# A change to a kernel

A Trainium2 kernel in raw Bass. Each change is traced through the code before it is run; then its result is given, and at the end why.

## The inputs

From the reference program:

~~~python
kernel_name = 'mk_lm_tower_d2_tok_ids4096_r4_d88e54'
~~~

The reference program's inputs, by name, type and shape:

~~~text
x: int32 [2, 1024]
L0_tok_W: float32 [1024, 4100]
L0_tok_b: float32 [1024]
L0_attn_w_down: float32 [128, 1024]
L0_attn_b_down: float32 [128]
L0_attn_w_up: float32 [1024, 128]
L0_attn_b_up: float32 [1024]
L0_attn_gate1: float32 []
L0_attn_hy_in_w: float32 [552, 128]
L0_attn_hy_conv_w: float32 [288, 1, 7]
L0_attn_hy_conv_b: float32 [288]
L0_attn_hy_dt_bias: float32 [4]
L0_attn_hy_A_log: float32 [4]
L0_attn_hy_D: float32 [4]
L0_attn_hy_fcD_w: float32 [4, 256]
L0_attn_hy_norm_w: float32 [256]
L0_attn_hy_out_w: float32 [128, 256]
L0_ffn_base_W: float32 [1024, 1024]
L0_ffn_router_W: float32 [8, 1024]
L0_ffn_lora_A: float32 [8, 1024, 16]
L0_ffn_lora_B: float32 [8, 16, 1024]
L1_attn_W_in: float32 [4096, 1024]
L1_attn_conv_w: float32 [2048, 4]
L1_attn_conv_b: float32 [2048]
L1_attn_Wx: float32 [96, 2048]
L1_attn_dt_ln_w: float32 [64]
L1_attn_b_ln_w: float32 [16]
L1_attn_c_ln_w: float32 [16]
L1_attn_Wdt: float32 [2048, 64]
L1_attn_dt_bias: float32 [2048]
L1_attn_A: float32 [2048, 16]
L1_attn_D_param: float32 [2048]
L1_attn_W_out: float32 [1024, 2048]
L1_ffn_ternary: int8 [1024, 1024]
L1_ffn_scales: float32 [8192]
~~~

## The kernel

This version passes the check below. Parts that the changes do not touch are left out, as marked.

~~~python
import concourse.bass as bass
from concourse import mybir
from contextlib import ExitStack
P = 128
FP = mybir.dt.float32
I32 = mybir.dt.int32
U32 = mybir.dt.uint32
ALU = mybir.AluOpType
ACT = mybir.ActivationFunctionType
HID = 1024
TOK = 2048
ROW = 1024
KT = HID // P
BANK = 512
LN_EPS = 1e-5
ORDER = 4
VOC1 = HID + 1
DIN = 256
DST = 16
TAP_NOW, TAP_BEFORE = 6, 5
EXPERTS, RANK = 8, 16
ER = EXPERTS * RANK
LORA_SCALE = 2.0
CHUNKS = 4
HALF = 256
LN_EXP = "natural_log_exp_and_others"
C_ROW0 = 32
class Steps:
    def __init__(self, engine, sem):
        self.engine, self.sem, self.at, self.reg = engine, sem, 0, None
    def value(self):
        return self.at if self.reg is None else self.reg + self.at
    def link(self, instruction):
        self.mark(instruction)
        self.wait()
    def mark(self, instruction):
        instruction.then_inc(self.sem, 1)
        self.at += 1
    def wait(self):
        self.engine.wait_ge(self.sem, self.value())
def apart(engine, sem):
    engine.sem_inc(sem, 1)
def identity(nc, pool, tile, sem):
    nc.gpsimd.memset(tile, 0.0).then_inc(sem, 1)
    pool.wait_ge(sem, 1)
    nc.gpsimd.affine_select(out=tile, in_=tile, compare_op=ALU.not_equal, fill=1.0, base=0,
                            pattern=[[-1, P]], channel_multiplier=1).then_inc(sem, 1)
def layer0(nc, a, h_dram):
    with ExitStack() as ctx:
        def sb(name, shape, dt=FP):
            return ctx.enter_context(nc.sbuf_tensor(name, shape, dt))
        def sem(name):
            return ctx.enter_context(nc.semaphore(name))
# ... lines 54 to 79 left out
        H = sb("l0_H", [P, 2, 4, HID])
        X = sb("l0_X", [P, 2, HID])
# ... lines 82 to 95 left out
        BC = Bs
# ... lines 97 to 110 left out
        ps = ctx.enter_context(nc.psum_tensor("l0_ps", [P, 8, BANK], FP))
        s_const = sem("l0_const")
# ... lines 113 to 166 left out
        def group(q, last):
            return q // 2, q % 2, (4 + q) % 8 if q < 4 or last else (5, 0)[q % 2]
        def rows(c, tt):
            return h_dram[bass.ds(c * HALF + ((tt // 2) * ROW + (tt % 2) * P), P), :]
        block = ctx.enter_context(nc.Block())
        @block.sync
        def _(sp_):
            sp_.wait_ge(s_xi0, 1)
            for k in range(ORDER):
                back = ORDER - 1 - k
                for b in range(2):
                    r0 = 8 * b
                    if back == 0:
                        sp_.dma_start(xi[r0:r0 + 8, k, :], a["x"][b, :].rearrange("(j p) -> j p", p=P)).then_inc(s_xi, 16)
                    else:
                        sp_.dma_start(xi[r0:r0 + 1, k, back:P], a["x"][b:b + 1, 0:P - back]).then_inc(s_xi, 16)
                        sp_.dma_start(xi[r0 + 1:r0 + 8, k, :],
                                      a["x"][b, P - back:ROW - back].rearrange("(j p) -> j p", p=P)).then_inc(s_xi, 16)
            sp_.dma_start(tok_b[:], a["tok_b"].partition_broadcast(P)).then_inc(s_w, 16)
            sp_.dma_start(up_b[:], a["up_b"].partition_broadcast(P)).then_inc(s_w, 16)
            for dst, name in ((in_z, "in_z"), (in_x, "in_x"), (in_bc, "in_bc"), (in_dt, "in_dt"),
                              (w_fc, "w_fc"), (w_out, "w_hout"), (col, "col"), (conv_x, "conv_x"),
                              (conv_bc, "conv_bc")):
                sp_.dma_start(dst[:], a[name]).then_inc(s_w, 16)
            sp_.wait_ge(s_emb[0], 16 * ORDER)
            sp_.dma_start(w_down[:], a["w_down"]).then_inc(s_wdown, 16)
            sp_.wait_ge(s_emb[1], 16 * ORDER * 2)
            for dst, name in ((w_up, "w_up"), (w_lora, "w_lora"), (w_lora_b, "w_lora_b"), (w_base, "w_base")):
                sp_.dma_start(dst[:], a[name]).then_inc(s_wbig, 16)
            for c in range(CHUNKS):
                for tt in range(4):
                    sp_.wait_ge(s_h2, c * 8 + 2 * tt + 2)
                    sp_.dma_start(rows(c, tt), H[:, c % 2, tt, :]).then_inc(s_store[tt], 16)
            for tt in range(4):
                sp_.wait_ge(s_store[tt], 16 * CHUNKS)
        @block.gpsimd
        def _(pool):
            nc.gpsimd.memset(xi[:], HID).then_inc(s_xi0, 1)
            identity(nc, pool, ident[:], s_const)
            nc.gpsimd.memset(ones[:], 1.0).then_inc(s_const, 1)
            nc.gpsimd.memset(eps[:], LN_EPS).then_inc(s_const, 1)
            nc.gpsimd.iota(iota_i[:], pattern=[[1, EXPERTS]], base=0, channel_multiplier=0).then_inc(s_const, 1)
            pool.wait_ge(s_const, 5)
            nc.gpsimd.tensor_copy(iota[:], iota_i[:]).then_inc(s_const, 1)
            pool.wait_ge(s_idx, 1)
            def gather(c, tt):
                pool.wait_ge(s_emb_free, c * 4 + (tt + 1))
                nc.gpsimd.tensor_copy(idx_now[:, tt, :], idx[:, c * 2 + 8 * (tt // 2) + tt % 2, :]).then_inc(s_now, 1)
                pool.wait_ge(s_now, c * 4 + (tt + 1))
                for k in range(ORDER):
                    nc.gpsimd.indirect_dma_start(
                        out=emb[:, tt % 2, k, :], out_offset=None, in_=a["tok_W"],
                        in_offset=bass.IndirectOffsetOnAxis(ap=idx_now[:, tt, k:k + 1], axis=0))\
                        .then_inc(s_emb[tt % 2], 16)
            def up_base(c, tt):
                h = H[:, c % 2, tt, :]
                if c == 0 and tt == 0:
                    pool.wait_ge(s_w, 16 * 11)
                pool.wait_ge(s_x, c * 8 + (tt + 1))
                nc.gpsimd.tensor_tensor(h, h, X[:, tt % 2, :], ALU.add).then_inc(s_hx, 1)
                pool.wait_ge(s_hx, c * 4 + (tt + 1))
                nc.gpsimd.tensor_tensor(h, h, up_b[:], ALU.add).then_inc(s_hb, 1)
            for n in range(4 * CHUNKS + 2):
                if n < 4 * CHUNKS:
                    gather(n // 4, n % 4)
                if n >= 2:
                    up_base((n - 2) // 4, (n - 2) % 4)
# ... lines 234 to 241 left out
            def transposes(tt, base):
                pe.wait_ge(s_x, base + tt + 1)
                for h in range(2):
                    for q in range(4):
                        k = 4 * h + q
                        ins = nc.tensor.transpose(ps[:, 2 * tt + h, P * q:P * q + P],
                                                  X[:, tt % 2, P * k:P * k + P], ident[:])
                    ins.then_inc(s_xt, 1)
            def product(out, parts):
                for n, (lhsT, rhs) in enumerate(parts):
                    ins = nc.tensor.matmul(out, lhsT, rhs, start=(n == 0), stop=(n == len(parts) - 1))
                return ins
            def mixture(q, last=False):
                tt, h, bank = group(q, last)
                product(ps[:, bank, :], [(xTb[:, k, P * tt:P * tt + P], w_base[:, k, BANK * h:BANK * h + BANK])
                                         for k in range(KT)]
                        + [(midT[:, tt, :], w_lora_b[:, BANK * h:BANK * h + BANK])]).then_inc(s_base, 1)
# ... lines 259 to 337 left out
        def _(act):
# ... lines 339 to 343 left out
            def inverse_std(tt, base):
                act.wait_ge(s_var, base + tt + 1)
                step.link(nc.scalar.activation(lnv[:, tt:tt + 1], mv[:, tt, 1:2], ACT.Ln, bias=eps[:]))
                nc.scalar.activation(rstd[:, tt:tt + 1], lnv[:, tt:tt + 1], ACT.Exp, scale=-0.5).then_inc(s_rstd, 1)
            def transposed(tt, base, xT):
                for h in range(2):
                    act.wait_ge(s_xt, base + (2 * tt + h + 1))
                    nc.scalar.activation(xT[:, 4 * h:4 * h + 4, P * tt:P * tt + P],
                                         ps[:, 2 * tt + h, :].rearrange("p (k t) -> p k t", t=P), ACT.Copy)\
                        .then_inc(s_xT, 1)
            def embedded(c):
                inverse_std(0, c * 8)
                for tt in range(1, 4):
                    inverse_std(tt, c * 8)
                    transposed(tt - 1, c * 16, xTa)
                transposed(3, c * 16, xTa)
            nc.scalar.preload_act_table_set(LN_EXP)
            embedded(0)
            for c in range(CHUNKS):
                act.wait_ge(s_down, c + 1)
                nc.scalar.activation(xm[:], ps[:, 4, :], ACT.Gelu, bias=b_down).then_inc(s_xm, 1)
                for r in range(2):
# ... lines 366 to 393 left out
                    act.wait_ge(s_ho, n)
                    nc.scalar.activation(hout[:, r, :], ps[:, 6, :], ACT.Copy).then_inc(s_hout, 1)
                for tt in range(4):
                    inverse_std(tt, c * 8 + 4)
                for tt in range(4):
                    transposed(tt, c * 16 + 8, xTb)
                for tt in range(4):
                    act.wait_ge(s_gap, c * 4 + (tt + 1))
                    nc.scalar.activation(r2[:, tt, 1:2], r2[:, tt, 0:1], ACT.Exp).then_inc(s_e2, 1)
                for tt in range(4):
                    act.wait_ge(s_midt, c * 4 + (tt + 1))
                    nc.scalar.activation(midT[:, tt, :], ps[:, 2 * tt + 1, 0:P], ACT.Copy).then_inc(s_midT, 1)
                if c < CHUNKS - 1:
                    embedded(c + 1)
        @block.vector
        def _(dve):
# ... lines 410 to 417 left out
            nc.vector.tensor_copy(idx[:].rearrange("p g k -> p k g"),
                                  ps[:, 0, 0:16 * ORDER].rearrange("p (k g) -> p k g", g=16)).then_inc(s_idx, 1)
            dve.wait_ge(s_const, 6)
            dve.wait_ge(s_w, 16 * 11)
            dve.wait_ge(s_alpha, 1)
            step.link(ts_(alpha[:, 1:2], alpha[:, 0:1], -1.0, 1.0, ALU.mult, ALU.add))
            def mean_var(tt, src):
                for h in range(2):
                    ins = nc.vector.bn_stats(stats[:, tt, h, :], src[:, tt, BANK * h:BANK * h + BANK])
                step.link(ins)
                apart(dve, s_apart_dve)
                nc.vector.bn_aggr(mv[:, tt, :], stats[:, tt, :, :]).then_inc(s_var, 1)
            def normalise(tt, base, src):
                if base + tt >= 2:
                    dve.wait_ge(s_xt, 2 * (base + tt - 1))
                dve.wait_ge(s_rstd, base + tt + 1)
                ts_(X[:, tt % 2, :], src[:, tt, :], mv[:, tt, 0:1], rstd[:, tt:tt + 1], ALU.subtract, ALU.mult)\
                    .then_inc(s_x, 1)
# ... lines 436 to 448 left out
            def mixed(c, q):
                tt, h, bank = group(q, c == CHUNKS - 1)
                half = H[:, c % 2, tt, BANK * h:BANK * h + BANK]
                dve.wait_ge(s_base, c * 8 + q + 1)
                tt_(half, ps[:, bank, :], half, ALU.add).then_inc(s_h2, 1)
            for tt in range(4):
                embed(0, tt)
            for c in range(CHUNKS):
                h = H[:, c % 2]
                for r in range(2):
# ... lines 459 to 463 left out
                    for t in range(2):
                        stt(cv[:, t, :], ps[:, 2 + t, HALF:BANK], conv_x[:, t, TAP_NOW:TAP_NOW + 1], cv[:, t, :],
                            ALU.mult, ALU.add).then_inc(s_cv, 1)
                    dve.wait_ge(s_in, n * 4 - 2)
                    n_bc = C_ROW0 + DST
                    step.link(ts_(cvb[:], ps[0:n_bc, 4, 0:HALF], conv_bc[:, TAP_BEFORE:TAP_BEFORE + 1], None, ALU.mult))
                    stt(cvb[:], ps[0:n_bc, 4, HALF:BANK], conv_bc[:, TAP_NOW:TAP_NOW + 1], cvb[:],
                        ALU.mult, ALU.add).then_inc(s_cv, 1)
                    dve.wait_ge(s_bcs, n * 2)
                    tt_(BC[:], Bs[:], Cs[:], ALU.mult).then_inc(s_bcp, 1)
                    dve.wait_ge(s_sp, n)
                    for t in range(2):
# ... lines 476 to 490 left out
                    dve.wait_ge(s_zs, n)
                    tt_(yz[:], yq[:], zs[:], ALU.mult).then_inc(s_yz, 1)
                    if c:
                        mixed(c - 1, 4 + 2 * r)
# ... lines 495 to 502 left out
                step.link(stt(hmix, xm[:], alpha[:, 0:1], hmix, ALU.mult, ALU.add))
                tt_(hmix, hmix, xm[:], ALU.add).then_inc(s_hmix, 1)
                for tt in range(4):
                    dve.wait_ge(s_up, c * 4 + (tt + 1))
                    dve.wait_ge(s_hb, c * 4 + (tt + 1))
                    tile_h = h[:, tt, :].rearrange("p (h n) -> p h n", h=2)
                    tt_(tile_h, ps[:, 2 * tt:2 * tt + 2, :], tile_h, ALU.add).then_inc(s_h1, 1)
                    dve.wait_ge(s_h1, c * 4 + (tt + 1))
                    mean_var(tt, h)
# ... lines 512 to 540 left out
FR = mybir.dt.float32r
DI = 2048
DT = DI // P
NS = 16
DT_RANK = 64
B_ROW, C_ROW, SSM = 64, 96, 112
TAPS = 4
RMS_EPS = 1e-6
UNITS = TOK // BANK
COLS = TAPS + 3 + NS
CONV_B, DT_B, D_P, A_0 = TAPS, TAPS + 1, TAPS + 2, TAPS + 3
HB, DL, YB, UB, GB = 0, 4, 5, 6, 7
SX = 6
OUT_ORDER = (2, 3, 0, 1)
OVER_H = 24
REP = 5
FOLDED = (0, 2, 4)
CONV_AT = (4, 5, 6)
DELTA_AT = 3
PROJECT_AT = (0, 8, 8, 10, 12, 14, 16, 16, 16)
ORDER_Y = (1, 0, 3, 2, 5, 4, 6, 7)
def layer1(nc, a, h_dram, y_dram, out):
    with ExitStack() as ctx:
        def sb(name, shape, dt=FP):
            return ctx.enter_context(nc.sbuf_tensor(name, shape, dt))
        def sem(name):
            return ctx.enter_context(nc.semaphore("l1_" + name))
        ident = sb("l1_ident", [P, P])
        identr = sb("l1_identr", [P, P], FR)
        block1 = sb("l1_block1", [SSM, SSM])
        eps5 = sb("l1_eps5", [P, 1])
        eps6 = sb("l1_eps6", [P, 1])
        rlen = sb("l1_rlen", [SSM, 1])
        cols = sb("l1_cols", [P, DT, COLS])
        ln_w = sb("l1_ln_w", [SSM, 1])
        w_dt = sb("l1_w_dt", [DT_RANK, P])
        state = sb("l1_state", [P, DT, NS])
        halo = sb("l1_halo", [P, DT, TAPS - 1])
        ssm = sb("l1_ssm", [SSM, BANK])
# ... lines 580 to 592 left out
        ps = ctx.enter_context(nc.psum_tensor("l1_ps", [P, 8, BANK], FP))
        slab_at = -(-nc.sbuf_base // 32) * 32
        slab = sb("l1_slab", [P, 20 * HID + 16])
        def at(name, offset, shape, dt=FP, base=slab_at):
            return nc.alloc_sbuf_tensor_at("l1_" + name, shape, dt, offset=base + offset)
        KB = 1024
        rep = at("rep", 0, [P, 2 * NS, BANK])
        dBu = at("dBu", 64 * KB, [P, 2, 4, BANK])
        H = at("H", 48 * KB, [P, 4, HID])
# ... lines 602 to 619 left out
        delta, du = s3[:, 0:2, :], s3[:, 2:4, :]
        def column(j, n):
            return cols[:, bass.ds(j, 1), n:n + 1].rearrange("p a n -> p (a n)")
        def tile(t, j):
            return t[:, bass.ds(j, 1), :].rearrange("p a n -> p (a n)")
        def acc_bank(K):
            return UB if K else YB
        def slice3(t, j):
            return t[bass.ds(j, 1), :, :].rearrange("a p n -> p (a n)")
        s_const = sem("const")
# ... lines 630 to 663 left out
        s_spl = sem("spl_s")
        s_delta = sem("delta")
        s_du = sem("du")
        s_dBu = sem("dBu_s")
        s_dA = sem("dA")
        s_scan = sem("scan")
        s_g = sem("g_s")
        s_gs = sem("g_sum")
        s_sum = sem("sum")
        s_yt = sem("yt")
        s_y = sem("y")
        s_ys = [sem(f"ys{n}") for n in range(2)]
        s_fin = [sem(f"fin{n}") for n in range(2)]
# ... lines 677 to 690 left out
        def rows(dram, K, t):
            return dram[K * BANK + t * P:K * BANK + (t + 1) * P, :]
        def norms_before(K):
            return 4 * (min(K + 2, UNITS) + K)
        def tiles(engine, body, first, last):
            for j in range(first):
                body(j, j % 2, j, False)
            with engine.Fori(0, (last - first) // 2) as jj:
                for par in range(2):
                    body(jj * 2 + (first + par), (first + par) % 2, first, False)
            for j in range(last, DT):
                body(j, j % 2, first, j == DT - 1)
        @block.sync
        def _(sp):
            for dst, name in ((cols, "cols"), (ln_w, "ln_w")):
                sp.dma_start(dst[:], a[name]).then_inc(s_w, 16)
            def norm_loads(K, before, tiles_=range(4)):
                for t in tiles_:
                    if t >= 2:
                        sp.wait_ge(s_xt, 2 * (before + t - 1))
                    sp.dma_start(Hn[:, t % 2, :], rows(h_dram, K, t)).then_inc(s_hn[t % 2], 16)
            def w_u(K, i):
                sp.dma_start(ring[:, 0, :], slice3(a["w_in"], i)).then_inc(s_winu, 16)
            def w_g(K, i):
                sp.dma_start(ring[:, 1, :], slice3(a["w_in"], i + DT)).then_inc(s_wing, 16)
# ... lines 716 to 726 left out
            for K in range(UNITS):
# ... lines 728 to 734 left out
                sp.dma_start(w_dt[:], a["w_dt"][1, :, :]).then_inc(s_wdt, 16)
                def tile_transfers(j, par, early, last, K=K, more=more):
                    m = K * DT + j
                    if early >= 1:
                        sp.wait_ge(s_y, m)
                        sp.dma_start(slice3(y_dram, m - 1), tile(u, j - 1)).then_inc(s_ys[1 - par], 16)
                    if last is not True and not (isinstance(j, int) and j >= DT - 2):
                        sp.wait_ge(s_dl, m + 2)
# ... lines 743 to 749 left out
                sp.wait_ge(s_y, K * DT + DT)
                sp.dma_start(slice3(y_dram, K * DT + DT - 1), tile(u, DT - 1)).then_inc(s_ys[1], 16)
                for j in range(DT):
                    sp.wait_ge(s_ys[j % 2], 16 * (K * (DT // 2) + j // 2 + 1))
# ... lines 754 to 760 left out
                def tern_loads(k, K=K):
                    if k >= 2:
                        sp.wait_ge(s_wf, K * KT + k - 1)
                    sp.dma_start(tern[:, k % 2, :].bitcast(I32), a["tern"][k, :, :]).then_inc(s_tern[k % 2], 16)
                    sp.dma_start(srow[:, k % 2, :], a["scales"][k, :].partition_broadcast(P)).then_inc(s_tern[k % 2], 16)
# ... lines 766 to 780 left out
            sp.wait_ge(s_out, UNITS * 64)
        @block.gpsimd
        def _(pool):
            identity(nc, pool, ident[:], s_const)
            nc.gpsimd.memset(eps5[:], LN_EPS).then_inc(s_const, 1)
            nc.gpsimd.memset(eps6[:], RMS_EPS).then_inc(s_const, 1)
            nc.gpsimd.memset(block1[:], 0.0).then_inc(s_const, 1)
            pool.wait_ge(s_const, 5)
            for r0, r1, n in ((0, DT_RANK, DT_RANK), (B_ROW, C_ROW, NS), (C_ROW, SSM, NS)):
                nc.gpsimd.memset(block1[r0:r1, r0:r1], 1.0).then_inc(s_const, 1)
                nc.gpsimd.memset(rlen[r0:r1, :], 1.0 / n).then_inc(s_const, 1)
            for K in range(UNITS):
                pool.wait_ge(s_sg, K * DT + DT + 1)
                pool.wait_ge(s_u, K * DT + DT + 1)
                pool.wait_ge(s_repa, K * NS + NS // 2)
                pool.wait_ge(s_repd, K * NS + NS // 2)
                def gated(j, K=K):
                    pool.wait_ge(s_yt, K * DT + j + 2)
                    nc.gpsimd.tensor_tensor(tile(u, j), tile(u, j), tile(sg, j), ALU.mult).then_inc(s_y, 1)
                def fold(j, n, K=K):
                    p = FOLDED[n]
                    pool.wait_ge(s_g, (K * DT + j) * 8 + (p + 3))
                    nc.gpsimd.tensor_tensor(g[:, p % 4, 0, :], g[:, p % 4, 0, :], g[:, p % 4, 1, :], ALU.add)\
                        .then_inc(s_gs, 1)
                def states(j, par, early, last, K=K, gated=gated):
                    m = K * DT + j
                    pool.wait_ge(s_delta, m + 1)
                    nc.gpsimd.tensor_tensor(du[:, par, :], delta[:, par, :], tile(u, j), ALU.mult).then_inc(s_du, 1)
                    pool.wait_ge(s_du, m + 1)
                    for q in range(4):
                        if q == 0 and early >= 1:
                            fold(j - 1, 2)
                        if q >= 2:
                            fold(j, q - 2)
                        pool.wait_ge(s_scan, m * NS + (q * 4 + 4))
                        nc.gpsimd.tensor_tensor(dBu[:, q % 2, :, :], du[:, par, :].unsqueeze(1).to_broadcast([P, 4, BANK]),
                                                rep[:, 4 * q:4 * q + 4, :], ALU.mult).then_inc(s_dBu, 1)
                        if q == 1 and early >= 1:
                            gated(j - 1)
                tiles(pool, states, 2, 16)
                fold(DT - 1, 2)
                gated(DT - 1)
        @block.tensor
        def _(pe):
            pe.sem_inc(s_sum, 8)
            pe.wait_ge(s_const, 11)
            def transposes(t, src, x_done):
                pe.wait_ge(s_x, x_done)
                for h in range(2):
                    for q in range(4):
                        k = 4 * h + q
                        ins = nc.tensor.transpose(ps[:, 2 * t + h, P * q:P * q + P],
                                                  src[:, t % 2, P * k:P * k + P], ident[:])
                    ins.then_inc(s_xt, 1)
            def product(out_, parts):
                for n, (lhsT, rhs) in enumerate(parts):
                    ins = nc.tensor.matmul(out_, lhsT, rhs, start=(n == 0), stop=(n == len(parts) - 1))
                return ins
# ... lines 839 to 851 left out
            def dt_product(K, j):
                m = K * DT + j
                pe.wait_ge(s_wdt, m * 16 + 16)
                if not (K == 0 and isinstance(j, int) and j == 0):
                    pe.wait_ge(s_delta, m)
                product(ps[:, DL, :], [(w_dt[:], ssm[0:DT_RANK, :])]).then_inc(s_dl, 1)
# ... lines 858 to 870 left out
            def dt_b_c(K):
                w = w_x if K else w_x0
                pe.wait_ge(s_wx, K * 16 + 16)
                pe.wait_ge(s_u, K * DT + DT + 1)
                product(ps[0:SSM, SX, :], [(w[:, j, :], u[:, j, :]) for j in range(DT)]).then_inc(s_ssm, 1)
            def mean_squares(K):
                pe.wait_ge(s_sqr, K + 1)
                product(ps[0:SSM, SX + 1, :], [(block1[:], sqr[:])]).then_inc(s_ms, 1)
            dt_b_c(0)
            mean_squares(0)
            for K in range(UNITS):
# ... lines 882 to 885 left out
                for n in range(2 * NS):
                    if n >= 3:
                        s = s_repa if n % 2 else s_repd
                        pe.wait_ge(s, K * NS + (n - 3) // 2 + 1)
                    row = (B_ROW if n < NS else C_ROW) + n % NS
                    pick = identr[0:SSM, row:row + 1].to_broadcast([SSM, P])
                    product(ps[:, REP + n % 3, :], [(pick, sh[:]), (pick, sl[:])]).then_inc(s_bp, 1)
                pe.wait_ge(s_repa, K * NS + NS)
                pe.wait_ge(s_repd, K * NS + NS)
                def y_sums(j, par, early, last, K=K, more=more):
                    m = K * DT + j
                    for at_, p in enumerate(ORDER_Y):
# ... lines 898 to 906 left out
                        else:
                            pe.wait_ge(s_g, m * 8 + (p + 3))
                        for n in range(1 if p in FOLDED else 2):
                            ins = nc.tensor.matmul(ps[:, YB, :], ident[:], g[:, p % 4, n, :],
# ... lines 911 to 916 left out
                def split_products(parts, w, first, last, free=None):
                    for t in range(4):
                        if free:
                            free(t)
                        xh_, xl_ = parts(t)
                        for n, (l, r) in enumerate(((xh_, 0), (xh_, 1), (xl_, 0))):
                            for h in range(2):
                                ins = nc.tensor.matmul(ps[:, 2 * t + h, :], l, w[r][:, BANK * h:BANK * h + BANK],
                                                       start=(first and n == 0), stop=(last and n == 2))
                    return ins
                def scan_banks_free(t, K=K, more=more):
                    if t == YB // 2:
                        pe.wait_ge(s_yt, K * DT + DT + 1)
                    if t == UB // 2 and more:
                        pe.wait_ge(s_u, (K + 2) * DT + 1)
                        pe.wait_ge(s_sg, (K + 2) * DT + 1)
                for j in range(DT):
                    pe.wait_ge(s_lo, K * DT + j + 1)
                    split_products(lambda t: (yh[:, j % 2, P * t:P * t + P], yl[:, j % 2, P * t:P * t + P]),
                                   (wh[:, j % 2, :], wl[:, j % 2, :]), j == 0, j == DT - 1,
                                   scan_banks_free if j == 0 else None).then_inc(s_po, 1)
                if more:
                    pe.wait_ge(s_h3, K * 4 + 1)
# ... lines 940 to 959 left out
                for k in range(KT):
                    pe.wait_ge(s_fl, K * KT + k + 1)
                    split_products(lambda t: (xh[:, k, P * t:P * t + P], xl[:, k, P * t:P * t + P]),
                                   (wh[:, k % 2, :], wl[:, k % 2, :]), k == 0, k == KT - 1).then_inc(s_pf, 1)
                pe.wait_ge(s_h4, K * 4 + (2 if more else 4))
        @block.scalar
        def _(act):
            act.wait_ge(s_const, 11)
            act.wait_ge(s_w, 16 * 2)
            act.sem_inc(s_up, 1)
            act.sem_inc(s_sg, 1)
            act.sem_inc(s_u, 1)
            step = Steps(act, s_act)
            nc.scalar.activation(identr[:], ident[:], ACT.Copy)
            def inverse_std(t, done):
                act.wait_ge(s_var, done)
                step.link(nc.scalar.activation(lnv[:, t:t + 1], mv[:, t, 1:2], ACT.Ln, bias=eps5[:]))
                nc.scalar.activation(rstd[:, t:t + 1], lnv[:, t:t + 1], ACT.Exp, scale=-0.5).then_inc(s_rstd, 1)
            def transposed(t, dst, done):
                for h in range(2):
                    act.wait_ge(s_xt, done + 2 * t + h + 1)
                    nc.scalar.activation(dst[:, 4 * h:4 * h + 4, P * t:P * t + P],
                                         ps[:, 2 * t + h, :].rearrange("p (k t) -> p k t", t=P), ACT.Copy)\
                        .then_inc(s_xT, 1)
            def softplus(K, j, par, part):
                if part == 0:
                    act.wait_ge(s_dl, K * DT + j + 1)
                    step.mark(nc.scalar.activation(delta[:, par, :], ps[:, DL, :], ACT.Relu, bias=column(j, DT_B)))
                elif part == 1:
                    step.link(nc.scalar.activation(spl[:], ps[:, DL, :], ACT.Abs, bias=column(j, DT_B)))
                elif part == 2:
                    step.link(nc.scalar.activation(spl[:], spl[:], ACT.Exp, scale=-1.0))
                else:
                    nc.scalar.activation(ps[:, DL, :], spl[:], ACT.Ln, bias=1.0).then_inc(s_spl, 1)
            def take_u(K, i):
                m = K * DT + i
                act.wait_ge(s_pu, m + 1)
                act.wait_ge(s_conv, m)
                act.wait_ge(s_u, m + 1)
                step.mark(nc.scalar.activation(up[:, TAPS - 1:], ps[:, UB, :], ACT.Copy))
                if K % 2:
                    step.link(nc.scalar.activation(up[:, 0:TAPS - 1], tile(halo, i), ACT.Copy))
                else:
                    step.link(nc.scalar.activation(tile(halo, i), ps[:, UB, BANK - TAPS + 1:BANK], ACT.Copy))
                nc.scalar.activation(ps[:, acc_bank(K), :], ps[:, UB, :], ACT.Copy, scale=column(i, TAPS - 1))\
                    .then_inc(s_up, 1)
            def silu_gate(K, i):
                m = K * DT + i
                act.wait_ge(s_pg, m + 1)
                if K:
                    act.wait_ge(s_y, m - DT + 1)
                nc.scalar.activation(tile(sg, i), ps[:, GB, :], ACT.Silu).then_inc(s_sg, 1)
            def silu_u(K, i, par=0, half=0):
                m = K * DT + i
                act.wait_ge(s_conv, m + 1)
                if K:
                    act.wait_ge(s_ys[par], ((K - 1) * (DT // 2) + half + 1) * 16)
                nc.scalar.activation(tile(u, i), ps[:, acc_bank(K), :], ACT.Silu, bias=column(i, CONV_B)).then_inc(s_u, 1)
            nc.scalar.preload_act_table_set(LN_EXP)
            for t in range(4):
                inverse_std(t, t + 1)
                transposed(t, xh, 0)
            def high_weights(i, slot):
                act.wait_ge((s_winu, s_wing)[slot], 16 * i + 16)
                nc.scalar.activation(wh[:, slot, :], ring[:, slot, :], ACT.Copy).then_inc(s_wh[slot], 1)
            def project_0(i, more):
                take_u(0, i)
                if more:
                    high_weights(i + 1, 0)
                silu_gate(0, i)
                if more:
                    high_weights(i + 1, 1)
                silu_u(0, i)
# ... lines 1033 to 1045 left out
            def inverse_rms(K):
                act.wait_ge(s_ssm, K + 1)
                nc.scalar.activation(sqr[:], ps[0:SSM, SX, :], ACT.Square).then_inc(s_sqr, 1)
                act.wait_ge(s_ms, K + 1)
                step.link(nc.scalar.activation(rr[:], ps[0:SSM, SX + 1, :], ACT.Ln, scale=rlen[:], bias=eps6[0:SSM, :]))
                nc.scalar.activation(rr[:], rr[:], ACT.Exp, scale=-0.5).then_inc(s_rr, 1)
            inverse_rms(0)
            for K in range(UNITS):
                more = K + 1 < UNITS
                act.wait_ge(s_ssmn, K + 1)
                if K:
                    act.wait_ge(s_fl, K * KT)
                nc.scalar.activation(sh[:], ssm[:], ACT.Copy).then_inc(s_sh, 1)
                for part in range(4):
                    softplus(K, 0, 0, part)
                for n in range(0, 2 * NS, 2):
                    act.wait_ge(s_bp, K * 2 * NS + n + 1)
                    if K and n == OVER_H:
                        act.wait_ge(s_out, K * 64)
                    nc.scalar.activation(rep[:, n, :], ps[:, REP + n % 3, :], ACT.Copy).then_inc(s_repa, 1)
                def decays(j, par, half, early, last, K=K, more=more):
                    m = K * DT + j
                    act.wait_ge(s_delta, m + 1)
                    for n in range(NS):
                        if n % 2 == 0:
                            act.wait_ge(s_g, m * 8 + (n // 2 + 1))
                        nc.scalar.activation(ps[:, HB + n % 4, :], delta[:, par, :], ACT.Exp, scale=column(j, A_0 + n))\
                            .then_inc(s_dA, 1)
                        if n == 3 and more and early >= 2:
                            silu_u(K + 1, j - 2, par, half - 1)
                            silu_gate(K + 1, j - 2)
                            nc.scalar.preload_act_table_set(LN_EXP)
                        if 3 <= n < 7 and not last:
                            softplus(K, j + 1, 1 - par, n - 3)
                        if n == 8 and more and early >= 1:
                            take_u(K + 1, j - 1)
# ... lines 1082 to 1093 left out
                def high(j, K=K):
                    act.wait_ge(s_fin[j % 2], K * 256 + (j // 2) * 32 + 32)
                    if j >= 2:
                        act.wait_ge(s_po, K * DT + j - 1)
                    elif K:
                        act.wait_ge(s_pf, K * KT)
                    nc.scalar.activation(yh[:, j % 2, :], yr[:, j % 2, :], ACT.Copy)
                    nc.scalar.activation(wh[:, j % 2, :], wr[:, j % 4, :], ACT.Copy).then_inc(s_hi, 1)
                if more:
                    silu_u(K + 1, DT - 2, 0, DT // 2 - 1)
                    silu_gate(K + 1, DT - 2)
                    take_u(K + 1, DT - 1)
                high(0)
                high(1)
                if more:
                    silu_gate(K + 1, DT - 1)
                    silu_u(K + 1, DT - 1, 1, DT // 2 - 1)
                nc.scalar.preload_act_table_set(LN_EXP)
# ... lines 1112 to 1131 left out
                for k in range(KT):
                    act.wait_ge(s_wf, K * KT + k + 1)
                    if k >= 2:
                        act.wait_ge(s_pf, K * KT + k - 1)
                    nc.scalar.activation(wh[:, k % 2, :], ring[:, k % 2, :], ACT.Copy).then_inc(s_fh, 1)
        @block.vector
        def _(dve):
            dve.sem_inc(s_scan, 8)
            dve.sem_inc(s_g, 2)
            dve.sem_inc(s_yt, 1)
            dve.wait_ge(s_const, 11)
            dve.wait_ge(s_w, 16 * 2)
            step = Steps(dve, s_dve)
            tt_, ts_, stt = nc.vector.tensor_tensor, nc.vector.tensor_scalar, nc.vector.scalar_tensor_tensor
            def mean_var(t, src):
                for h in range(2):
                    ins = nc.vector.bn_stats(stats[:, t, h, :], src[:, BANK * h:BANK * h + BANK])
                step.link(ins)
                nc.vector.bn_aggr(mv[:, t, :], stats[:, t, :, :]).then_inc(s_var, 1)
            def project_norm(K, v0, tiles_=range(4)):
                for t in tiles_:
                    dve.wait_ge(s_hn[t % 2], K * 32 + (t // 2) * 16 + 16)
                    mean_var(t, Hn[:, t % 2, :])
                    dve.wait_ge(s_rstd, v0 + t + 1)
                    ts_(Hn[:, t % 2, :], Hn[:, t % 2, :], mv[:, t, 0:1], rstd[:, t:t + 1], ALU.subtract, ALU.mult)\
                        .then_inc(s_x, 1)
            def normalise_dt_b_c(K):
                dve.wait_ge(s_sqr, K + 1)
                ts_(raw[:], ps[0:SSM, SX, :], ln_w[:], None, ALU.mult).then_inc(s_raw, 1)
                dve.wait_ge(s_raw, K + 1)
                dve.wait_ge(s_rr, K + 1)
                tt_(ssm[:], raw[:], rr[:], ALU.mult).then_inc(s_ssmn, 1)
            def no_past(K):
                nc.vector.memset(up[:, 0:TAPS - 1], 0.0).then_inc(s_edge, 1)
                dve.wait_ge(s_edge, K // 2 + 1)
            def conv(K, i, part):
                m = K * DT + i
                acc = ps[:, acc_bank(K), :]
                if part == 0:
                    dve.wait_ge(s_up, m + 2)
                else:
                    step.wait()
                tap = stt(acc, up[:, part:part + BANK], column(i, part), acc, ALU.mult, ALU.add)
                if part < TAPS - 2:
                    step.mark(tap)
                else:
                    tap.then_inc(s_conv, 1)
            def make_delta(K, j, par):
                dve.wait_ge(s_spl, K * DT + j + 1)
                tt_(delta[:, par, :], ps[:, DL, :], delta[:, par, :], ALU.add).then_inc(s_delta, 1)
            def finish_y(K, j):
                m = K * DT + j
                dve.wait_ge(s_sum, m * 8 + 16)
                stt(tile(u, j), tile(u, j), column(j, D_P), ps[:, YB, :], ALU.mult, ALU.add).then_inc(s_yt, 1)
            def low(dst, src, high, sem_):
                tt_(dst, src, high.bitcast(FP), ALU.subtract).then_inc(sem_, 1)
            def low_ssm(K):
                dve.wait_ge(s_sh, K + 1)
                low(sl[:], ssm[:], sh[:], s_sl)
            def low_tiles(x0, ts=range(4)):
                for t in ts:
                    for h in range(2):
                        dve.wait_ge(s_xT, x0 + 2 * t + h + 1)
                        part = lambda x: x[:, 4 * h:4 * h + 4, P * t:P * t + P]
                        low(part(xl), ps[:, 2 * t + h, :].rearrange("p (k t) -> p k t", t=P), part(xh), s_xl)
            def low_weights(i, slot):
                dve.wait_ge(s_wh[slot], i + 1)
                low(wl[:, slot, :], ring[:, slot, :], wh[:, slot, :], s_wl[slot])
# ... lines 1200 to 1216 left out
            for K in range(UNITS):
# ... lines 1218 to 1222 left out
                for n in range(1, 2 * NS, 2):
                    dve.wait_ge(s_bp, K * 2 * NS + n + 1)
                    if K and n == OVER_H + 1:
                        dve.wait_ge(s_out, K * 64)
                    nc.vector.tensor_copy(rep[:, n, :], ps[:, REP + n % 3, :]).then_inc(s_repd, 1)
                dve.wait_ge(s_repa, K * NS + NS)
                if more and K % 2:
                    no_past(K + 1)
                def scan_tile(j, par, early, last, K=K, more=more, hf=hf):
                    m = K * DT + j
                    def scan(n):
                        dve.wait_ge(s_dA, m * NS + (n + 1))
                        if n % 4 == 0:
                            dve.wait_ge(s_dBu, m * 4 + (n // 4 + 1))
                        init = state[:, bass.ds(j, 1), n:n + 1].rearrange("p a n -> p (a n)") if hf else 0.0
                        nc.vector.tensor_tensor_scan(ps[:, HB + n % 4, :], ps[:, HB + n % 4, :],
                                                     dBu[:, (n // 4) % 2, n % 4, :], init, ALU.mult, ALU.add)\
                            .then_inc(s_scan, 1)
                    for p in range(8):
                        scan(2 * p)
                        scan(2 * p + 1)
                        if p == 1 and early >= 1:
                            finish_y(K, j - 1)
                        if p in CONV_AT and more and early >= 1:
                            conv(K + 1, j - 1, CONV_AT.index(p))
                        if p == DELTA_AT and not last:
                            make_delta(K, j + 1, 1 - par)
                        dve.wait_ge(s_sum, m * 8 + (ORDER_Y.index((p + 4) % 8) + 1 + (8 if p >= 4 else 0)))
                        dve.wait_ge(s_scan, m * NS + (2 * p + 2 + 8))
                        h2 = ps[:, HB + 2 * (p % 2):HB + 2 * (p % 2) + 2, :]
                        if hf == 0:
                            nc.vector.tensor_copy(state[:, bass.ds(j, 1), 2 * p:2 * p + 2],
                                                  h2[:, :, BANK - 1:BANK].rearrange("p n a -> p a n"))
                        tt_(g[:, p % 4, :, :], h2, rep[:, NS + 2 * p:NS + 2 * p + 2, :], ALU.mult).then_inc(s_g, 1)
                for j in range(4):
                    scan_tile(j, j % 2, j, False)
                at_, pairs = step.at, 5
                per = 2 * (TAPS - 2) if more else 0
                with dve.Fori(0, pairs) as jj:
# ... lines 1262 to 1280 left out
                for t in (3, 0, 1, 2):
                    Ht = H[:, t, :].rearrange("p (h n) -> p h n", h=2)
                    tt_(Ht, ps[:, 2 * t:2 * t + 2, :], Ht, ALU.add).then_inc(s_h3, 1)
                v0 = norms_before(K)
                x0 = 2 * v0
# ... lines 1286 to 1303 left out
                for k in range(KT):
                    dve.wait_ge(s_tern[k % 2], K * 128 + (k // 2) * 32 + 32)
                    if k >= 2:
                        dve.wait_ge(s_fl, K * KT + k - 1)
                    tt_(ring[:, k % 2, :], tern[:, k % 2, :], srow[:, k % 2, :], ALU.mult).then_inc(s_wf, 1)
                    dve.wait_ge(s_fh, K * KT + k + 1)
                    if k >= 2:
# ... lines 1311 to 1315 left out
                for t in OUT_ORDER:
                    Ht = H[:, t, :].rearrange("p (h n) -> p h n", h=2)
                    tt_(Ht, ps[:, 2 * t:2 * t + 2, :], Ht, ALU.add).then_inc(s_h4, 1)
def layouts(x, L0_tok_W, L0_tok_b, L0_attn_w_down, L0_attn_b_down, L0_attn_w_up, L0_attn_b_up, L0_attn_gate1,
            L0_attn_hy_in_w, L0_attn_hy_conv_w, L0_attn_hy_conv_b, L0_attn_hy_dt_bias, L0_attn_hy_D,
# ... lines 1321 to 1323 left out
    P, DIN, DST, HD = 128, 256, 16, 64
    def k_tiles(w_t):
        return w_t.reshape(-1, P, w_t.shape[1]).transpose(1, 0, 2)
    def channels(v):
        return v.reshape((-1, P) + v.shape[1:]).swapaxes(0, 1)
# ... lines 1329 to 1342 left out
    def apart(v):
        return np.concatenate([v[:DST], np.zeros_like(v[:DST]), v[DST:]])
# ... lines 1345 to 1357 left out
def layouts1(L1_attn_W_in, L1_attn_conv_w, L1_attn_conv_b, L1_attn_Wx, L1_attn_dt_ln_w, L1_attn_b_ln_w,
# ... lines 1359 to 1361 left out
    P, DI, NS, RANK = 128, 2048, 16, 64
    f = L1_attn_W_in.dtype
    def channels(v):
        return v.reshape(-1, P, v.shape[1]).swapaxes(0, 1)
    def rows_padded(w):
        return np.concatenate([w[:RANK + NS], np.zeros((NS,) + w.shape[1:], f), w[RANK + NS:]], axis=0)
# ... lines 1368 to 1378 left out
def tower(nc, a, out):
    h_dram = nc.dram_tensor("residual", (TOK, HID), FP).ap()
    layer0(nc, a, h_dram)
    y_dram = nc.dram_tensor("gated_y", (UNITS * DT, P, BANK), FP).ap()
    layer1(nc, a, h_dram, y_dram, out)
def kernel(**inputs):
# ... lines 1385 to 1390 left out
    a = {name: nc.dram_tensor(f"in_{name}", v.shape, mybir.dt.from_np(v.dtype), kind="ExternalInput").ap()
         for name, v in arrays.items()}
    out = nc.dram_tensor("out", (TOK, HID), FP, kind="ExternalOutput").ap()
# ... lines 1394 to 1397 left out
~~~

## The check

Each version is built for the chip and then run in the instruction-level simulator with its race detector on. The run must end, and the outputs must be finite and agree with the reference within bounds. A version can fail by a data race, a semaphore race, a deadlock, NaN or inf, wrong values, a read of memory that it has not written, or a refusal by the build. The simulator fills memory that was never written with NaN and refuses most reads of bytes that still belong to an earlier tile.

## Change 1, to the kernel above

~~~diff
--- before.py
+++ after.py
@@ -570,6 +570,9 @@
         block1 = sb("l1_block1", [SSM, SSM])
         eps5 = sb("l1_eps5", [P, 1])
         eps6 = sb("l1_eps6", [P, 1])
+        zero = sb("l1_zero", [P, 1])
+        decay0 = sb("l1_decay0", [P, 2, NS])
+        carry = sb("l1_carry", [P, 2, NS])
         rlen = sb("l1_rlen", [SSM, 1])
         cols = sb("l1_cols", [P, DT, COLS])
         ln_w = sb("l1_ln_w", [SSM, 1])
@@ -667,6 +670,10 @@
         s_dBu = sem("dBu_s")
         s_dA = sem("dA")
         s_scan = sem("scan")
+        s_state = sem("state")
+        s_decay0 = sem("decay0")
+        s_carry = sem("carry")
+        s_raw_dBu = sem("dBu_raw")
         s_g = sem("g_s")
         s_gs = sem("g_sum")
         s_sum = sem("sum")
@@ -784,8 +791,9 @@
             identity(nc, pool, ident[:], s_const)
             nc.gpsimd.memset(eps5[:], LN_EPS).then_inc(s_const, 1)
             nc.gpsimd.memset(eps6[:], RMS_EPS).then_inc(s_const, 1)
+            nc.gpsimd.memset(zero[:], 0.0).then_inc(s_const, 1)
             nc.gpsimd.memset(block1[:], 0.0).then_inc(s_const, 1)
-            pool.wait_ge(s_const, 5)
+            pool.wait_ge(s_const, 6)
             for r0, r1, n in ((0, DT_RANK, DT_RANK), (B_ROW, C_ROW, NS), (C_ROW, SSM, NS)):
                 nc.gpsimd.memset(block1[r0:r1, r0:r1], 1.0).then_inc(s_const, 1)
                 nc.gpsimd.memset(rlen[r0:r1, :], 1.0 / n).then_inc(s_const, 1)
@@ -794,6 +802,8 @@
                 pool.wait_ge(s_u, K * DT + DT + 1)
                 pool.wait_ge(s_repa, K * NS + NS // 2)
                 pool.wait_ge(s_repd, K * NS + NS // 2)
+                if K % 2:
+                    pool.wait_ge(s_state, (K // 2 + 1) * DT * 8)
                 def gated(j, K=K):
                     pool.wait_ge(s_yt, K * DT + j + 2)
                     nc.gpsimd.tensor_tensor(tile(u, j), tile(u, j), tile(sg, j), ALU.mult).then_inc(s_y, 1)
@@ -806,15 +816,29 @@
                     m = K * DT + j
                     pool.wait_ge(s_delta, m + 1)
                     nc.gpsimd.tensor_tensor(du[:, par, :], delta[:, par, :], tile(u, j), ALU.mult).then_inc(s_du, 1)
+                    if K % 2:
+                        pool.wait_ge(s_decay0, m - (K // 2 + 1) * DT + 1)
+                        pool.wait_ge(s_dBu, m * 4)
+                        nc.gpsimd.tensor_tensor(carry[:, par, :], decay0[:, par, :], tile(state, j), ALU.mult)\
+                            .then_inc(s_carry, 1)
                     pool.wait_ge(s_du, m + 1)
                     for q in range(4):
                         if q == 0 and early >= 1:
                             fold(j - 1, 2)
                         if q >= 2:
                             fold(j, q - 2)
-                        pool.wait_ge(s_scan, m * NS + (q * 4 + 4))
+                        pool.wait_ge(s_scan, m * 8 + (q * 2 + 2))
                         nc.gpsimd.tensor_tensor(dBu[:, q % 2, :, :], du[:, par, :].unsqueeze(1).to_broadcast([P, 4, BANK]),
-                                                rep[:, 4 * q:4 * q + 4, :], ALU.mult).then_inc(s_dBu, 1)
+                                                rep[:, 4 * q:4 * q + 4, :], ALU.mult)\
+                            .then_inc(s_raw_dBu if K % 2 else s_dBu, 1)
+                        if K % 2:
+                            odd_m = m - (K // 2 + 1) * DT
+                            if q == 0:
+                                pool.wait_ge(s_carry, odd_m + 1)
+                            pool.wait_ge(s_raw_dBu, odd_m * 4 + (q + 1))
+                            heads = dBu[:, q % 2, 1::2, 0:1].rearrange("p n a -> p (n a)")
+                            nc.gpsimd.tensor_tensor(heads, heads, carry[:, par, 4 * q + 1:4 * q + 4:2], ALU.add)\
+                                .then_inc(s_dBu, 1)
                         if q == 1 and early >= 1:
                             gated(j - 1)
                 tiles(pool, states, 2, 16)
@@ -823,7 +847,7 @@
         @block.tensor
         def _(pe):
             pe.sem_inc(s_sum, 8)
-            pe.wait_ge(s_const, 11)
+            pe.wait_ge(s_const, 12)
             def transposes(t, src, x_done):
                 pe.wait_ge(s_x, x_done)
                 for h in range(2):
@@ -925,6 +949,8 @@
                                                        start=(first and n == 0), stop=(last and n == 2))
                     return ins
                 def scan_banks_free(t, K=K, more=more):
+                    if t == 0 and K % 2 == 0:
+                        pe.wait_ge(s_state, (K // 2 + 1) * DT * 8)
                     if t == YB // 2:
                         pe.wait_ge(s_yt, K * DT + DT + 1)
                     if t == UB // 2 and more:
@@ -964,7 +990,7 @@
                 pe.wait_ge(s_h4, K * 4 + (2 if more else 4))
         @block.scalar
         def _(act):
-            act.wait_ge(s_const, 11)
+            act.wait_ge(s_const, 12)
             act.wait_ge(s_w, 16 * 2)
             act.sem_inc(s_up, 1)
             act.sem_inc(s_sg, 1)
@@ -1063,14 +1089,34 @@
                     if K and n == OVER_H:
                         act.wait_ge(s_out, K * 64)
                     nc.scalar.activation(rep[:, n, :], ps[:, REP + n % 3, :], ACT.Copy).then_inc(s_repa, 1)
+                def keep_state(j, p, K=K):
+                    act.wait_ge(s_scan, (K * DT + j) * 8 + (p + 1 + 4))
+                    h2 = ps[:, HB + 2 * (p % 2):HB + 2 * (p % 2) + 2, :]
+                    nc.scalar.activation(state[:, bass.ds(j, 1), 2 * p:2 * p + 2],
+                                         h2[:, :, BANK - 1:BANK].rearrange("p n a -> p a n"), ACT.Copy)\
+                        .then_inc(s_state, 1)
                 def decays(j, par, half, early, last, K=K, more=more):
                     m = K * DT + j
                     act.wait_ge(s_delta, m + 1)
+                    if K % 2:
+                        odd_m = m - (K // 2 + 1) * DT
+                        if not isinstance(j, int) or odd_m >= 2:
+                            act.wait_ge(s_carry, odd_m - 1)
                     for n in range(NS):
+                        start = n % 2
                         if n % 2 == 0:
+                            if K % 2 == 0 and (early >= 1 or n >= 4):
+                                keep_state(j if n >= 4 else j - 1, (n // 2 - 2) % 8)
+                                act.wait_ge(s_state, (m - K // 2 * DT) * 8 + (n // 2 - 1))
                             act.wait_ge(s_g, m * 8 + (n // 2 + 1))
-                        nc.scalar.activation(ps[:, HB + n % 4, :], delta[:, par, :], ACT.Exp, scale=column(j, A_0 + n))\
-                            .then_inc(s_dA, 1)
+                        if start:
+                            nc.scalar.activation(ps[:, HB + n % 4, 0:1], zero[:], ACT.Copy)
+                        nc.scalar.activation(ps[:, HB + n % 4, start:], delta[:, par, start:], ACT.Exp,
+                                             scale=column(j, A_0 + n)).then_inc(s_dA, 1)
+                        if n == 1 and K % 2:
+                            nc.scalar.activation(decay0[:, par, :], cols[:, bass.ds(j, 1), A_0:A_0 + NS]
+                                                 .rearrange("p a n -> p (a n)"), ACT.Exp, scale=delta[:, par, 0:1])\
+                                .then_inc(s_decay0, 1)
                         if n == 3 and more and early >= 2:
                             silu_u(K + 1, j - 2, par, half - 1)
                             silu_gate(K + 1, j - 2)
@@ -1102,6 +1148,9 @@
                 if more:
                     silu_u(K + 1, DT - 2, 0, DT // 2 - 1)
                     silu_gate(K + 1, DT - 2)
+                    if K % 2 == 0:
+                        keep_state(DT - 1, 6)
+                        keep_state(DT - 1, 7)
                     take_u(K + 1, DT - 1)
                 high(0)
                 high(1)
@@ -1136,10 +1185,10 @@
                     nc.scalar.activation(wh[:, k % 2, :], ring[:, k % 2, :], ACT.Copy).then_inc(s_fh, 1)
         @block.vector
         def _(dve):
-            dve.sem_inc(s_scan, 8)
+            dve.sem_inc(s_scan, 4)
             dve.sem_inc(s_g, 2)
             dve.sem_inc(s_yt, 1)
-            dve.wait_ge(s_const, 11)
+            dve.wait_ge(s_const, 12)
             dve.wait_ge(s_w, 16 * 2)
             step = Steps(dve, s_dve)
             tt_, ts_, stt = nc.vector.tensor_tensor, nc.vector.tensor_scalar, nc.vector.scalar_tensor_tensor
@@ -1226,21 +1275,22 @@
                         dve.wait_ge(s_out, K * 64)
                     nc.vector.tensor_copy(rep[:, n, :], ps[:, REP + n % 3, :]).then_inc(s_repd, 1)
                 dve.wait_ge(s_repa, K * NS + NS)
+                if hf:
+                    dve.wait_ge(s_state, (K // 2 + 1) * DT * 8)
                 if more and K % 2:
                     no_past(K + 1)
                 def scan_tile(j, par, early, last, K=K, more=more, hf=hf):
                     m = K * DT + j
-                    def scan(n):
-                        dve.wait_ge(s_dA, m * NS + (n + 1))
-                        if n % 4 == 0:
-                            dve.wait_ge(s_dBu, m * 4 + (n // 4 + 1))
-                        init = state[:, bass.ds(j, 1), n:n + 1].rearrange("p a n -> p (a n)") if hf else 0.0
-                        nc.vector.tensor_tensor_scan(ps[:, HB + n % 4, :], ps[:, HB + n % 4, :],
-                                                     dBu[:, (n // 4) % 2, n % 4, :], init, ALU.mult, ALU.add)\
-                            .then_inc(s_scan, 1)
+                    def scan_pair(p):
+                        dve.wait_ge(s_dA, m * NS + (2 * p + 2))
+                        if p % 2 == 0:
+                            dve.wait_ge(s_dBu, m * 4 + (p // 2 + 1))
+                        h2 = ps[:, HB + 2 * (p % 2):HB + 2 * (p % 2) + 2, :].rearrange("p n t -> p (n t)")
+                        b2 = dBu[:, (p // 2) % 2, 2 * (p % 2):2 * (p % 2) + 2, :].rearrange("p n t -> p (n t)")
+                        past = state[:, bass.ds(j, 1), 2 * p:2 * p + 1].rearrange("p a n -> p (a n)") if hf else 0.0
+                        nc.vector.tensor_tensor_scan(h2, h2, b2, past, ALU.mult, ALU.add).then_inc(s_scan, 1)
                     for p in range(8):
-                        scan(2 * p)
-                        scan(2 * p + 1)
+                        scan_pair(p)
                         if p == 1 and early >= 1:
                             finish_y(K, j - 1)
                         if p in CONV_AT and more and early >= 1:
@@ -1248,11 +1298,8 @@
                         if p == DELTA_AT and not last:
                             make_delta(K, j + 1, 1 - par)
                         dve.wait_ge(s_sum, m * 8 + (ORDER_Y.index((p + 4) % 8) + 1 + (8 if p >= 4 else 0)))
-                        dve.wait_ge(s_scan, m * NS + (2 * p + 2 + 8))
+                        dve.wait_ge(s_scan, m * 8 + (p + 1 + 4))
                         h2 = ps[:, HB + 2 * (p % 2):HB + 2 * (p % 2) + 2, :]
-                        if hf == 0:
-                            nc.vector.tensor_copy(state[:, bass.ds(j, 1), 2 * p:2 * p + 2],
-                                                  h2[:, :, BANK - 1:BANK].rearrange("p n a -> p a n"))
                         tt_(g[:, p % 4, :, :], h2, rep[:, NS + 2 * p:NS + 2 * p + 2, :], ALU.mult).then_inc(s_g, 1)
                 for j in range(4):
                     scan_tile(j, j % 2, j, False)
~~~

### Trace

1. The diff in order.
- New SBUF tensors: `zero` [P,1], `decay0` and `carry` [P,2,NS]; new semaphores `s_state`, `s_decay0`, `s_carry`, `s_raw_dBu`.
- Pool start: one more memset, so `s_const` goes from 11 to 12 and the inner wait from 5 to 6.
- Pool, odd K: waits for `s_state`, makes `carry = decay0 * state`, adds it into column 0 of the odd rows of `dBu`. Its `s_scan` waits use 8 per tile.
- PE: before t == 0 in even K, waits for `s_state`.
- ACT: `keep_state` copies the last scan column to `state`; odd n gets a zero at column 0 and Exp from column 1; odd K also makes `decay0`.
- DVE: prefill of `s_scan` is 4; one scan covers two banks; the `state` copy is gone; odd K waits for `s_state`.

2. Constants. The identity gives 2, then eps5, eps6, zero and block1 make 6. The loop adds 3 * 2 = 6, total 12. PE, ACT and DVE all wait for 12, so `zero` is written before ACT reads it. The tensors add 260 bytes per partition before padding. The total cannot be formed because declarations are left out, and the growth is small.

3. Does the joined scan compute two separate recurrences? Pair p flattens banks 2(p%2) and 2(p%2)+1, 1024 fp32. `b2` takes rows 2(p%2) and the next of slot (p//2)%2, which matches n = 2p and 2p+1. At element 512 the decay is 0, so the value becomes `dBu[...,0]`, as needed with zero history. For odd K that head must hold dBu + exp(A*delta0)*state. `heads` picks rows 1 and 3, and `carry[:, par, 4*q+1:4*q+4:2]` picks 4q+1 and 4q+3. The even n takes `past` as its initial value. The algebra holds. Only one tensor input is in PSUM, and GpSimd touches SBUF only.

4. Is the zero at column 0 visible to DVE? It has no increment; the next ACTIVATE on that bank increments `s_dA`, and the scan waits for `m * NS + (2 * p + 2)`. ScalarE is a strict FIFO by the Trainium skill's PSUM page. The two writes cover columns 0 and 1..511. The bank itself was freed by the `s_g` wait at n-1, which covers both banks of the pair.

5. `s_scan` counts. With prefill 4, scan p of tile m brings 4 + 8m + p + 1. DVE waits for m*8 + p+1+4, exactly that. Pool at q needs pairs below 2(q-1) finished: m*8 + 2q + 2 - 4 = m*8 + 2q - 2 pairs. For q=2, pairs 0 and 1 of the tile are done and slot 0 is free. For q=0, it is pairs up to 5 of the previous tile. These match the old bounds.

6. `s_state` counts. K=0, j=0: n=4 keeps pair 0 and waits for 1; n=14 keeps pair 5 and waits for 6. At j=1, n=0 keeps (0,6) and waits for 8-1 = 7; n=2 keeps (0,7) and waits for 8. K=2, j=0, n=4: (32-16)*8+1 = 129. The last tile's pairs 6 and 7 are kept after the loop under `more`, true for K=0 and K=2; totals are 128 and 256. Pool and DVE wait for (K//2+1)*128 in odd K. These agree.

7. Can ACT overwrite `h2` before `keep_state` has read it? At n=0 it keeps pair 6, banks 0 and 1, then waits for `s_state` before writing bank 0. PE's overwrite of banks 0 and up after an even unit is closed by `pe.wait_ge(s_state, ...)` at t == 0, ahead of its later t. DVE cannot rescan the banks until `s_dA` rises, which follows.

8. Does DVE's multiply share the banks with `keep_state`? After scan p, ACT needs only `s_scan`, and DVE's `tt_(g..., h2, ...)` needs only `s_scan` and `s_sum`. Nothing orders the two accesses, as `s_g` is awaited after `keep_state`. Both are reads, so no bytes can be wrong by memory order. The Trainium skill's PSUM page, however, counts ScalarE read against VectorE read on one bank and quadrant as a collision on the chip. The passing code makes DVE wait for `s_sqr` before its read of bank SX, which keeps such a pair apart there. Whether the race detector reports two reads is not settled by the printed lines. This stays open as the chief risk.

9. `decay0` and `carry`. K=1: odd_m = j; K=3: 48+j-32 = 16+j. ACT, before rewriting `decay0[par]`, waits for `s_carry` odd_m-1, meaning tile odd_m-2 is consumed; the first two tiles of K=1 skip it. Pool waits for `s_decay0` odd_m+1. `carry[par]` is rewritten after `s_dBu` m*4, so older heads are done, and it is read after `s_carry` odd_m+1. Raw counts are odd_m*4+q+1, and final `s_dBu` is still four per tile. The increments of each semaphore come from one engine.

10. `state` rewrite in K=2 by ACT: it follows a K=2 scan, which follows all K=1 DVE scans and, through `s_dBu`, all K=1 carries. Closed.

11. Deadlock in odd K? Pool now holds `fold(j-1,2)` until ACT reaches n=1 of tile j. ACT's n=0 needs `s_g` m*8+1, which is g of pair 6 of tile j-1. That multiply waits for the sum of p=2, whose `ORDER_Y` index is 3 and precedes p=4. Folds 0 and 1 and dBu q=3 are already issued in tile j-1. ACT's `s_delta` needs `make_delta` at p=3 of the previous tile, also earlier. The chain moves. PE's lines are partly left out in `y_sums`.

12. Deadlock in even K? At n=8 `keep_state` wants scan 2, which needs `s_dA` 6. At n=10 it wants scan 3, needing n=7, before DVE reaches conv at p=4. `take_u` after n=8 feeds that conv. At p=3 `make_delta` needs softplus part 3, issued after n=6 with no wait on later pairs. The final keeps precede `high(0)`, so PE's `s_lo` wait cannot block them. No cycle.

13. Tables: Copy is in every set by the Trainium skill's ScalarE page, and `decay0`'s Exp comes at n=1, after the LN_EXP preload and before Silu at n=3. Its `scale` is a [P,1] operand whose delta was awaited.

14. Forecast: counts, values and waits agree. The riskiest memory change is ACT's reuse of banks after `keep_state`, closed by the `s_state` wait. The only thing left is the unordered pair of reads in step 8, which would surface as a bank conflict if the check counts reads. A pass is more likely than not.

Verdict before the run: it passes the check (chance of passing: 66 in 100).

### Result

The version failed with a data race.

~~~text
PsumBankConflict: PSUM bank conflict (core 0): Activation READ(l1_ps) and the earlier DVE READ(l1_ps) both use PSUM bank 0, partitions 0-31, and nothing orders them: the earlier instruction is DVE instruction #761 and engine Activation is only synchronized with DVE instructions through #760.
Prior Instruction I-14326 : DVE TensorTensor wait:S[l1_scan]>=5 out=[dt.float32@l1_g_set:[[4096, 128], [1, 1024]]] in=[dt.float32@l1_ps_set:[[4096, 128], [1, 1024]], dt.float32@l1_rep_3364_set+8192:[[16384, 128], [1, 1024]]] op=AluOpType.mult  update:S[l1_g_s]++1
Current Instruction I-9868 : ACT Activation wait:S[l1_scan]>=5 out=[dt.float32@l1_state_set:[[256, 128], [1, 2]]] in=[dt.float32@l1_ps_set+511:[[4096, 128], [512, 2]], 0, 1, 0] func=ActivationFunctionType.Copy  update:S[l1_state]++1
~~~

## Trying a fix

Step 8 found this pair. Both instructions wait for `l1_scan` >= 5, pair 0 of tile 0: the DVE multiply, #761, which updates `l1_g_s`, and `keep_state`, which updates `l1_state`. ACT must instead wait in `s_g` for that pair's multiply.

~~~diff
--- before.py
+++ after.py
@@ -1091,5 +1091,5 @@
                     nc.scalar.activation(rep[:, n, :], ps[:, REP + n % 3, :], ACT.Copy).then_inc(s_repa, 1)
                 def keep_state(j, p, K=K):
-                    act.wait_ge(s_scan, (K * DT + j) * 8 + (p + 1 + 4))
+                    act.wait_ge(s_g, (K * DT + j) * 8 + (p + 3))
                     h2 = ps[:, HB + 2 * (p % 2):HB + 2 * (p % 2) + 2, :]
                     nc.scalar.activation(state[:, bass.ds(j, 1), 2 * p:2 * p + 2],
~~~

With the prefill of 2, the multiply of pair p brings `s_g` to 8 per tile plus p + 3, and it follows its scan. Inside `decays` this equals the `s_g` wait already there, so no new dependency arises. The two last keeps now wait for pairs 6 and 7 of tile 15, which need `s_sum`; `take_u` of tile 15 comes later and likely is not needed by those sums. That, and faults hidden so far in odd units, are the remaining risks. Chance of passing: 80 in 100.

The patched version passed the check.

The run confirms that `act.wait_ge(s_g, ...)` in `keep_state` cures the conflict, with right values and no deadlock; the patched version was not run on a chip. It gives up the overlap of the state copy with the multiply of the same pair, and keeps the rest of the change. The forecast's remark on `take_u` and the sums guesses at left-out lines of `y_sums`; the run showed no deadlock there. No other printed place needs mending.

## Why change 1 failed

The deciding rule is in the Trainium skill's PSUM page: a ScalarE read that overlaps a VectorE read in one bank and quadrant raises `PSUM_COLLISION`, and the readers mostly get wrong data. A chip would be harmed when the two overlap, which is likely with one release for both. Before the change DVE itself did the state copy, and ACT touched the bank only after its `s_g` wait.

The trace in hindsight. Step 8 found the exact pair and said that nothing orders it, then left it open with "Whether the race detector reports two reads is not settled by the printed lines". Step 14 turned that into a likely pass, although the skill page that step 8 itself cited counts two such reads as a collision; the result shows that the check files this as a data race. Also, "no bytes can be wrong by memory order" distracts: the page says that colliding reads mostly return wrong data.

The recounted totals for `s_scan`, `s_state` and `s_g` in the other steps hold, and the patched version passed with them unchanged.

To carry over. When a PSUM access moves to another engine, check that it is ordered against every access of the other engines to that bank and quadrant, reads against reads included; two waits for the same count do not order the two engines against each other.
